# Embedding bag: fifteen tables instead of fourteen go through the one-hot matmul path, and the gather schedule gets its own batch count

A Trainium2 kernel in raw Bass, reviewed for correctness before it was run.

## The reference

~~~python
import numpy as np
import jax
import jax.numpy as jnp
def _softmax(x, axis=-1):
    return jax.nn.softmax(x, axis=axis)
def _gelu(x):
    return jax.nn.gelu(x, approximate=True)
def _silu(x):
    return jax.nn.silu(x)
def _sigmoid(x):
    return jax.nn.sigmoid(x)
def _layernorm(x, axis=-1, eps=1e-05):
    m = jnp.mean(x, axis=axis, keepdims=True)
    v = jnp.var(x, axis=axis, keepdims=True)
    return (x - m) / jnp.sqrt(v + eps)
def _scatter_add(tgt, idx, src, axis=0):
    return tgt.at[idx].add(src)
def _segment_sum(src, seg, n):
    return jax.ops.segment_sum(src, seg, n)
kernel_name = 'mk_rec_standalone_d1_rec_r8_12985b'
def setup_inputs(seed: int=0):
    np.random.seed(seed)
    _w = jnp.asarray
    def _rec_inputs():
        import jax
        import jax.numpy as jnp
        _rk = jax.random.key(seed)
        r_ids = jax.random.randint(jax.random.fold_in(_rk, 1), (512, 32, 20), 0, 12500, jnp.int32)
        r_lengths = jax.random.randint(jax.random.fold_in(_rk, 2), (512, 32), 0, 21, jnp.int32)
        return (r_ids, r_lengths)
    r_ids, r_lengths = _rec_inputs()
    def _L0_rec_setup():
        import jax, jax.numpy as jnp
        import numpy as np
        B, F, V, L, E = (512, 32, 12500, 20, 64)
        key = jax.random.key(seed)
        k1, k2, k3 = jax.random.split(key, 3)
        ids = jax.random.randint(k1, (B, F, L), 0, V, dtype=jnp.int64)
        lengths = jax.random.randint(k2, (B, F), 0, L + 1, dtype=jnp.int64)
        tables = jax.random.normal(k3, (F, V, E), dtype=jnp.float32) * 0.02
        return {'ids': ids, 'lengths': lengths, 'tables': tables}
    _L0_rec_all = _L0_rec_setup()
    _L0_rec_in = {k: v for k, v in _L0_rec_all.items() if k in ('tables',)}
    del _L0_rec_all
    return {'r_ids': r_ids, 'r_lengths': r_lengths, 'L0_rec_tables': _L0_rec_in['tables']}
def reference(r_ids, r_lengths, L0_rec_tables):
    import jax
    import jax.numpy as jnp
    def _L0_rec_ref(ids, lengths, tables):
        import jax, jax.numpy as jnp
        import numpy as np
        B, F, V, L, E = (512, 32, 12500, 20, 64)
        F_, V_, E_ = tables.shape
        Bq, _, L_ = ids.shape
        flat = tables.reshape(F_ * V_, E_)
        offs = jnp.arange(F_, dtype=ids.dtype)[None, :, None] * V_
        emb = flat[ids + offs]
        mask = (jnp.arange(L_) < lengths[..., None]).astype(emb.dtype)
        pooled = jnp.einsum('bfle,bfl->bfe', emb, mask)
        out = pooled.reshape(Bq, F_ * E_)
        return jnp.nan_to_num(out)
    y = _L0_rec_ref(r_ids, r_lengths, L0_rec_tables)
    return y
_drawn_inputs = setup_inputs
def setup_inputs(seed=0):
    import zlib
    import numpy as np
    out = dict(_drawn_inputs(seed))
    spreads = {}
    factors = {}
    for name, (base, spread) in spreads.items():
        noise = np.random.default_rng([zlib.crc32(name.encode()), seed]).standard_normal(out[name].shape)
        drawn = base * np.exp(spread * noise) if base else spread * noise
        out[name] = jnp.asarray(drawn.astype(out[name].dtype))
    for name, factor in factors.items():
        out[name] = (out[name] * factor).astype(out[name].dtype)
    return out
~~~

## The kernel before

This version passed the check below.

~~~python
from contextlib import ExitStack
import concourse.bass as bass
from concourse import mybir
P = 128
M = 14
TRIO = 3
GROUP = 2 * TRIO
SETS = 3
PARTS = 3
CHUNKS = 7
PER_CHUNK = 6
LAG = 3
SLOW = 2
BUFFERS = 4
FIFTH = (0, 2, 1, 3, 4)
UP = (True, True, False, False, True)
BUFFER = (0, 1, 0, 2, 3)
SLOTS = len(BUFFER)
NEXT = ((2, 0), (1, 1), (0, 1), (3, 1), (4, 1))
SKIP = 1 << 22
DMA_SCRATCH = 15 * 1024
FMAX = 3.4028234663852886e38
MAGIC = 12582912.0
ALU = mybir.AluOpType
ACT = mybir.ActivationFunctionType
F32 = mybir.dt.float32
F16 = mybir.dt.float16
BF16 = mybir.dt.bfloat16
I32 = mybir.dt.int32
U8 = mybir.dt.uint8
AX_X = mybir.AxisListType.X
def geometry(B, V):
    J = -(-V // P)
    HALF = B // 2
    return J, HALF, 1 + CHUNKS * PER_CHUNK
def build_embedding_bag(nc, ids, lengths, tables, lookup_ids, lookup_lengths, lookup_place, ramps, triangle,
                        out_counted, out_gathered):
    B, F, L = ids.shape
    _, V, E = tables.shape
    J, HALF, GROUPS = geometry(B, V)
    G = F - M
    BLOCKS = B // P
    TILES = BLOCKS * G
    RANKS = TILES * P
    RECORD = L + 1
    WIDE = J * TRIO
    JC = J // CHUNKS
    CE = JC * E
    PADDED = GROUPS * GROUP
    N = M * 2 * GROUPS
    EXTRA = TILES - M * SLOTS
    TAKES = [M + (1 if k < EXTRA else 0) for k in range(SLOTS)]
    by_fifth = sorted(range(SLOTS), key=lambda k: FIFTH[k])
    FIRST = [sum(TAKES[m] for m in by_fifth[:FIFTH[k]]) for k in range(SLOTS)]
    COLUMN = [sum(TAKES[:k]) for k in range(SLOTS)]
    assert 0 <= EXTRA <= SLOTS and all(UP[:EXTRA]) and J % CHUNKS == 0 and PADDED >= HALF
    assert TRIO * L <= 64 and WIDE <= 512 and HALF == 2 * P and 2 * PARTS * E <= 512
    assert (M - 1) * V + J * P <= F * V and F * V + SKIP < 1 << 24
    table_rows = tables.rearrange("f v e -> (f v) e")
    sorted_records = nc.dram_tensor("sorted_records", (RANKS, RECORD), I32, kind="Internal").ap()
    counted_rows = out_counted.rearrange("(m p) n -> p m n", p=P)
    with ExitStack() as ctx:
        def sb(name, shape, dt):
            return ctx.enter_context(nc.sbuf_tensor(name, shape, dt))
        def psum(name, shape, dt):
            return ctx.enter_context(nc.psum_tensor(name, shape, dt))
        def sem(name):
            return ctx.enter_context(nc.semaphore(name))
        counts = [sb(f"counts{h}", [P, J, PADDED], BF16) for h in range(2)]
        table = sb("table", [P, PARTS, J * E], F32)
        onehot_p = sb("onehot_p", [P, PER_CHUNK // 2 + 1, P, 2], BF16)
        onehot_j = sb("onehot_j", [P, PER_CHUNK + 1, WIDE], BF16)
        ramp = sb("ramp", [P, 2 * P + WIDE], F16)
        place = sb("place", [P, 2], F32)
        p_of = sb("p_of", [P, N], U8)
        p_now = sb("p_now", [P, 2, GROUPS], F16)
        j_of = sb("j_of", [P, N], F16)
        pooled = sb("pooled", [P, BLOCKS * E], F32)
        row_now = sb("row_now", [P, BUFFERS, RECORD], I32)
        rows = sb("rows", [P, BUFFERS, L * E], F32)
        summed = sb("summed", [P, SLOTS * E], F32)
        place_summed = sb("place_summed", [P, SLOTS], I32)
        gathered = sb("gathered", [P, SLOTS * E], F32)
        place_now = sb("place_now", [P, SLOTS], I32)
        depth = sb("depth", [P, TILES], I32)
        arrival = sb("arrival", [P, TILES], I32)
        zero = sb("zero", [P, 1], F32)
        is_nan = sb("is_nan", [P, max(BLOCKS, SLOTS) * E], U8)
        rank = summed[:].bitcast(I32)[:, 0:TILES]
        scratch = counts[1][:].rearrange("p a b -> p (a b)").bitcast(I32)
        at = [0]
        def piece(n, dt=I32):
            at[0] += n
            v = scratch[:, at[0] - n:at[0]]
            return v if dt == I32 else v.bitcast(dt)
        look_id, look_len = piece(N), piece(N)
        work_a, work_b = piece(N, F32), piece(N, F32)
        id_tile = piece(TILES * L).rearrange("p (k n) -> p k n", k=BLOCKS)
        len_tile = piece(TILES)
        first_row = piece(G * L).rearrange("p (f l) -> p f l", l=L)
        position = piece(G * L).rearrange("p (f l) -> p f l", l=L)
        masked = piece(G * L).rearrange("p (f l) -> p f l", l=L)
        value = piece(L + 1)
        last_rank = piece(TILES)
        length = piece(TILES, F32)
        has = piece((L + 1) * TILES, F32)
        until = piece((L + 1) * TILES, F32)
        before = piece(L + 1, F32)
        shift = piece(L + 1, F32)
        below = piece(L + 1, F32)
        rank_f, depth_f, arrival_f = piece(TILES, F32), piece(TILES, F32), piece(TILES, F32)
        halves = piece(P + L + 1).bitcast(F16)
        tri, has_sum, before_h = halves[:, 0:2 * P], halves[:, 2 * P:2 * P + L + 1], halves[:, 2 * P + L + 1:2 * (P + L + 1)]
        record_words = rows[:].rearrange("p s n -> p (s n)").bitcast(I32)[:, (BUFFERS * L * E - TILES * RECORD):]
        records = record_words.rearrange("p (t w) -> p t w", w=RECORD)
        pairs = [psum(f"pairs{s}", [P, 2, 512], F32) for s in range(SETS)]
        sums = [psum(f"sums{h}", [P, 512], F32) for h in range(2)]
        ramps_in = sem("ramps_in")
        lookups_in = sem("lookups_in")
        gather_ids_in = sem("gather_ids_in")
        iotas_done = sem("iotas_done")
        prepared = sem("prepared")
        table_in = [sem(f"table_in{c}") for c in range(CHUNKS)]
        table_landed = sem("table_landed")
        rest_done = sem("rest_done")
        parts_ready = sem("parts_ready")
        table_used = sem("table_used")
        onehots_ready = sem("onehots_ready")
        counted = sem("counted")
        counts_saved = sem("counts_saved")
        sums_done = sem("sums_done")
        sums_read = sem("sums_read")
        p_now_ready = sem("p_now_ready")
        clean_step = sem("clean_step")
        waited = sem("waited")
        pooled_ready = sem("pooled_ready")
        pooled_stored = sem("pooled_stored")
        pooled_free = sem("pooled_free")
        lengths_in = sem("lengths_in")
        length_counts = sem("length_counts")
        ranked = sem("ranked")
        records_ready = sem("records_ready")
        records_out = sem("records_out")
        records_gone = sem("records_gone")
        first_rows_in = sem("first_rows_in")
        depths_ready = sem("depths_ready")
        buffer_zeroed = [sem(f"buffer_zeroed{s}") for s in range(SLOTS)]
        row_now_in = [sem(f"row_now_in{s}") for s in range(SLOTS)]
        gathered_free = sem("gathered_free")
        fill_begun = sem("fill_begun")
        rows_in = [sem(f"rows_in{s}") for s in range(SLOTS)]
        added = sem("added")
        gathered_ready = sem("gathered_ready")
        gathered_stored = sem("gathered_stored")
        def group(f, h, c, i):
            return f * (2 * GROUPS) + c * PER_CHUNK + (h * GROUPS + i + 1)
        def buffer_p(i):
            return (0, 0) if i < 0 else (1 + i // 2, i % 2)
        def pair(h, i):
            return pairs[(h + i + 1) % SETS]
        def tile(b, k):
            return FIRST[k] + b if UP[k] else FIRST[k] + TAKES[k] - 1 - b
        def first_in_buffer(k):
            return BUFFER.index(BUFFER[k]) == k
        def known(n, below):
            return isinstance(n, int) and n < below
        block = ctx.enter_context(nc.Block())
        @block.sync
        def _(sp):
            sp.dma_start(look_id, lookup_ids).then_inc(lookups_in, 16)
            sp.dma_start(look_len, lookup_lengths).then_inc(lookups_in, 16)
            sp.dma_start(ramp[:], ramps).then_inc(ramps_in, 16)
            sp.dma_start(place[:], lookup_place).then_inc(ramps_in, 16)
            sp.sem_inc(pooled_free, 1)
            def load(f, c):
                src = table_rows[bass.ds(f * V, J * P), :].rearrange("(p j) e -> p (j e)", j=J)
                sp.dma_start(table[:, 0, c * CE:(c + 1) * CE], src[:, c * CE:(c + 1) * CE]).then_inc(table_in[c], 16)
            def report(f, c):
                sp.wait_ge(table_in[c], f * 16 + 16)
                sp.sem_inc(table_landed, 1)
            def store(f):
                sp.wait_ge(pooled_ready, f + 1)
                sp.dma_start(counted_rows[:, :, bass.ds(f * E, E)],
                             pooled[:].rearrange("p (m e) -> p m e", e=E)).then_inc(pooled_stored, 16)
                sp.wait_ge(pooled_stored, f * 16 + 16)
                sp.sem_inc(pooled_free, 1)
            for c in range(CHUNKS):
                load(0, c)
            for c in range(CHUNKS):
                report(0, c)
            with sp.Fori(1, M) as f:
                for c in range(CHUNKS):
                    if c < CHUNKS - 1:
                        sp.wait_ge(table_used, (f - 1) * (CHUNKS - 1) + (c + 1))
                    else:
                        sp.wait_ge(sums_done, 2 * f)
                    load(f, c)
                    if c:
                        report(f, c - 1)
                report(f, CHUNKS - 1)
                store(f - 1)
            store(M - 1)
        @block.gpsimd
        def _(pool):
            for out, pattern, base, by in (
                (value, [[1, L + 1]], 0, 0),
                (first_row, [[V, G], [0, L]], M * V, 0),
                (position, [[0, G], [1, L]], 0, 0),
                (records[:, :, L], [[P, TILES]], 0, 1),
            ) + tuple(
                (last_rank[:, COLUMN[k]:COLUMN[k] + TAKES[k]], [[P if UP[k] else -P, TAKES[k]]], tile(0, k) * P + P - 1, 0)
                for k in range(SLOTS)
            ):
                nc.gpsimd.iota(out, pattern=pattern, base=base, channel_multiplier=by).then_inc(iotas_done, 1)
            last_row = pool.to_reg(F * V - 1)
            pool.sem_inc(gathered_free, 1)
            pool.wait_ge(records_ready, 1)
            for t in range(TILES):
                nc.gpsimd.indirect_dma_start(
                    out=sorted_records, out_offset=bass.IndirectOffsetOnAxis(ap=rank[:, t:t + 1], axis=0),
                    in_=records[:, t, :], in_offset=None).then_inc(records_out, 16)
            pool.wait_ge(records_out, 16 * TILES)
            for k in range(SLOTS):
                if first_in_buffer(k):
                    nc.gpsimd.dma_start(row_now[:, BUFFER[k], :],
                                        sorted_records[tile(0, k) * P:(tile(0, k) + 1) * P, :]).then_inc(first_rows_in, 16)
            nc.gpsimd.memset(record_words, 0).then_inc(records_gone, 1)
            pool.wait_ge(records_gone, 1)
            pool.wait_ge(depths_ready, 1)
            pool.wait_ge(first_rows_in, 16 * BUFFERS)
            def gather(b, k):
                pool.wait_ge(buffer_zeroed[k], b + 1)
                refills = b if first_in_buffer(k) else b + 1
                if not known(refills, 1):
                    pool.wait_ge(row_now_in[k], refills * 16)
                pool.sem_inc(fill_begun, 1)
                n = pool.value_load(depth[0:1, bass.ds(b + COLUMN[k], 1)], min_val=1, max_val=L)
                with ExitStack() as deeper:
                    for l in range(L):
                        if l:
                            deeper.enter_context(pool.If(n > l))
                        nc.gpsimd.indirect_dma_start(
                            out=rows[:, BUFFER[k], l * E:(l + 1) * E], out_offset=None, in_=table_rows,
                            in_offset=bass.IndirectOffsetOnAxis(ap=row_now[:, BUFFER[k], l:l + 1], axis=0),
                            bounds_check=last_row, oob_is_err=False).then_inc(rows_in[k], 16)
            def put(b, slots):
                pool.wait_ge(gathered_ready, b + 1)
                pool.sem_inc(fill_begun, 1)
                for k in range(slots):
                    nc.gpsimd.indirect_dma_start(
                        out=out_gathered, out_offset=bass.IndirectOffsetOnAxis(ap=place_now[:, k:k + 1], axis=0),
                        in_=gathered[:, k * E:(k + 1) * E], in_offset=None).then_inc(gathered_stored, 16)
            def free_gathered(b):
                pool.wait_ge(gathered_stored, (b + 1) * (16 * SLOTS))
                pool.sem_inc(gathered_free, 1)
            for k in range(SLOTS):
                gather(0, k)
            with pool.Fori(1, M) as b:
                gather(b, 0)
                gather(b, 1)
                put(b - 1, SLOTS)
                gather(b, 2)
                gather(b, 3)
                free_gathered(b - 1)
                gather(b, 4)
            put(M - 1, SLOTS)
            for k in range(EXTRA):
                gather(M, k)
            free_gathered(M - 1)
            put(M, EXTRA)
            pool.wait_ge(gathered_stored, 16 * TILES)
        @block.scalar
        def _(act):
            act.dma_start(len_tile.rearrange("p (k f) -> p k f", k=BLOCKS),
                          lengths[:, M:F].rearrange("(k p) f -> p k f", p=P)).then_inc(lengths_in, 16)
            act.dma_start(tri, triangle).then_inc(lengths_in, 16)
            act.dma_start(id_tile, ids[:, M:F, :].rearrange("(k p) f l -> p k (f l)", p=P)).then_inc(gather_ids_in, 16)
            def save_counts(f, h, c, i):
                g = PER_CHUNK * c + (i + 1)
                act.wait_ge(counted, group(f, h, c, i) + 1)
                dst = counts[h][:, :, bass.ds(g * GROUP, GROUP)].rearrange("p j (t b) -> p t j b", t=2)
                src = pair(h, i)[:, :, 0:WIDE].rearrange("p t (j b) -> p t j b", b=TRIO)
                nc.scalar.activation(dst, src, ACT.Copy).then_inc(counts_saved, 1)
            def refill(b, k):
                act.wait_ge(added, b * SLOTS + (k + 1))
                n, later = NEXT[k]
                act.dma_start(row_now[:, BUFFER[k], :],
                              sorted_records[bass.ds(tile(b + later, n) * P, P), :]).then_inc(row_now_in[n], 16)
                nc.scalar.activation(rows[:, BUFFER[k], :], zero[:].to_broadcast([P, L * E]),
                                     ACT.Copy).then_inc(buffer_zeroed[n], 1)
            def feature(f, first):
                for h in range(2):
                    save_counts(f, h, 0, -1)
                    turns = {0: ((0, 2), (2, CHUNKS)), 1: ((0, 1), (1, CHUNKS - SLOW + 1), (CHUNKS - SLOW + 1, CHUNKS))}[h]
                    slots = {0: ((0,), ()), 1: ((1,), (2,), (3, 4))}[h]
                    for (lo, hi), ks in zip(turns, slots):
                        with act.Fori(lo, hi) as c:
                            for i in range(PER_CHUNK):
                                save_counts(f, h, c, i)
                        if not first:
                            for k in ks:
                                refill(f - 1, k)
            feature(0, True)
            with act.Fori(1, M) as f:
                feature(f, False)
            for k in range(SLOTS):
                if NEXT[k][1] == 0 or NEXT[k][0] < EXTRA:
                    refill(M - 1, k)
        @block.tensor
        def _(pe):
            def count(f, h, c, i):
                n = group(f, h, c, i)
                pe.wait_ge(onehots_ready, n + 1)
                free = n - (SETS - 2 if h == 0 and c == 0 and i < 1 else SETS - 1)
                if not known(free, 1):
                    pe.wait_ge(counts_saved, free)
                k, x = buffer_p(i)
                for t in range(2):
                    last = nc.tensor.matmul(pair(h, i)[:, t, 0:WIDE], onehot_p[64 * t:64 * t + 64, k, :, x],
                                            onehot_j[64 * t:64 * t + 64, i + 1, :], start=True, stop=True)
                last.then_inc(counted, 1)
            parts = table[:].bitcast(BF16).rearrange("p t (j e x) -> p t j e x", e=E, x=2)
            def multiply(h, j0, j1):
                for j in range(j0, j1):
                    for k in range(HALF // P):
                        last = nc.tensor.matmul(sums[h][:, k * PARTS * E:(k + 1) * PARTS * E],
                                                counts[h][:, j, k * P:(k + 1) * P], parts[:, :, j, :, 1],
                                                start=(j == 0 and k == 0), stop=(j == J - 1), skip_group_check=True)
                if j1 == J:
                    last.then_inc(sums_done, 1)
                elif h == 1 and j1 % JC == 0:
                    last.then_inc(table_used, 1)
            def phase(f, h, with_counts=True, with_products=True):
                if with_counts:
                    count(f, h, 0, -1)
                if with_products:
                    pe.wait_ge(counts_saved, group(f, h, 0, -1))
                    free = 2 * f + (h - 1)
                    if not known(free, 1):
                        pe.wait_ge(sums_read, free)
                for c in range(CHUNKS):
                    for i in range(PER_CHUNK):
                        if with_counts:
                            count(f, h, c, i)
                        if with_products:
                            if h == 1 and i == 0:
                                pe.wait_ge(parts_ready, f * CHUNKS + (c + 1))
                            multiply(1 - h, c * JC + i * JC // PER_CHUNK, c * JC + (i + 1) * JC // PER_CHUNK)
            pe.wait_ge(length_counts, 1)
            at_rank = pairs[0][:, 0, 0:L + 1]
            nc.tensor.matmul(at_rank, tri[:, 0:P], has_sum, start=True, stop=False)
            nc.tensor.matmul(at_rank, tri[:, P:2 * P], before_h, start=False, stop=True)
            nc.tensor.matmul(pairs[0][:, 1, 0:L + 1], tri[:, P:2 * P], before_h, start=True, stop=True).then_inc(ranked, 1)
            phase(0, 0, with_products=False)
            phase(0, 1)
            with pe.Fori(1, M) as f:
                for h in range(2):
                    phase(f, h)
            phase(M, 0, with_counts=False)
        @block.vector
        def _(dve):
            done = [0]
            def step(ins):
                done[0] += 1
                ins.then_inc(prepared, 1)
                dve.wait_ge(prepared, done[0])
            def rows_of_block(k):
                idx = records[:, k * G:(k + 1) * G, 0:L]
                lens = len_tile[:, k * G:(k + 1) * G].unsqueeze(2).to_broadcast([P, G, L])
                nc.vector.tensor_tensor(masked, position, lens, ALU.is_ge)
                step(nc.vector.tensor_tensor(idx, id_tile[:, k, :].rearrange("p (f l) -> p f l", l=L), first_row, ALU.add))
                step(nc.vector.scalar_tensor_tensor(out=idx, in0=masked, scalar=float(SKIP), in1=idx,
                                                    op0=ALU.mult, op1=ALU.add))
            def by_value(x):
                return x.rearrange("p (v t) -> p v t", t=TILES)
            def over_tiles(x):
                return x.unsqueeze(2).to_broadcast([P, L + 1, TILES])
            def count_lengths():
                step(nc.vector.tensor_scalar(length, len_tile, 0.0, float(L), ALU.max, ALU.min))
                step(nc.vector.tensor_tensor(by_value(has), length.unsqueeze(1).to_broadcast([P, L + 1, TILES]),
                                             over_tiles(value), ALU.is_equal))
                step(nc.vector.tensor_tensor_scan(until, has, has, 0.0, ALU.add, ALU.max))
                ends = by_value(until)[:, :, TILES - 1]
                nc.vector.memset(before[:, 0:1], 0.0)
                step(nc.vector.tensor_copy(before[:, 1:L + 1], ends[:, 0:L]))
                nc.vector.tensor_copy(before_h, before)
                nc.vector.tensor_tensor(has_sum, ends, before, ALU.subtract).then_inc(length_counts, 1)
            def rank_bags():
                dve.wait_ge(ranked, 1)
                step(nc.vector.scalar_tensor_tensor(out=shift, in0=pairs[0][:, 0, 0:L + 1], scalar=-1.0, in1=before,
                                                    op0=ALU.add, op1=ALU.subtract))
                nc.vector.tensor_copy(below, pairs[0][:, 1, 0:L + 1])
                step(nc.vector.tensor_tensor(by_value(until), by_value(until), over_tiles(shift), ALU.add))
                step(nc.vector.tensor_tensor(until, until, has, ALU.mult))
                step(nc.vector.tensor_reduce(out=rank_f, in_=until.rearrange("p (v t) -> p t v", t=TILES),
                                             axis=AX_X, op=ALU.add))
                nc.vector.tensor_copy(rank, rank_f).then_inc(records_ready, 1)
            def find_depths():
                fits = has[:, 0:TILES * L].rearrange("p (t l) -> p t l", l=L)
                step(nc.vector.tensor_tensor(fits, below[:, 1:L + 1].unsqueeze(1).to_broadcast([P, TILES, L]),
                                             last_rank.unsqueeze(2).to_broadcast([P, TILES, L]), ALU.is_le))
                step(nc.vector.tensor_reduce(out=depth_f, in_=fits, axis=AX_X, op=ALU.add))
                step(nc.vector.tensor_scalar(depth_f, depth_f, 1.0, None, ALU.max))
                for k in range(SLOTS):
                    mine = slice(COLUMN[k], COLUMN[k] + TAKES[k])
                    nc.vector.tensor_tensor_scan(arrival_f[:, mine], depth_f[:, mine], depth_f[:, mine], 0.0, ALU.add, ALU.max)
                step(nc.vector.tensor_copy(depth[:], depth_f))
                step(nc.vector.tensor_scalar(arrival[:], arrival_f, 16.0, None, ALU.mult))
                dve.sem_inc(depths_ready, 1)
            def columns_of_lookups():
                step(nc.vector.tensor_scalar(work_a, look_id, 1.0 / J, 0.5 / J - 0.5, ALU.mult, ALU.add))
                step(nc.vector.tensor_scalar(work_b, work_a, MAGIC, MAGIC, ALU.add, ALU.subtract))
                nc.vector.tensor_copy(p_of[:], work_b)
                step(nc.vector.scalar_tensor_tensor(out=work_a, in0=work_b, scalar=-float(J), in1=look_id,
                                                    op0=ALU.mult, op1=ALU.add))
                step(nc.vector.tensor_scalar(work_b, work_a, float(TRIO), place[:, 1:2], ALU.mult, ALU.add))
                step(nc.vector.scalar_tensor_tensor(out=j_of[:], in0=look_len, scalar=place[:, 0:1], in1=work_b,
                                                    op0=ALU.is_gt, op1=ALU.mult))
            ramp_twice = ramp[:, 0:2 * P].rearrange("p (n x) -> p n x", x=2)
            def onehots(f, h, c, i):
                n = group(f, h, c, i)
                free = n - (PER_CHUNK - 2) if i % 2 == 0 else n - (PER_CHUNK - 1)
                if not known(free, 1):
                    dve.wait_ge(counted, free)
                k, x = buffer_p(i)
                if i < 0:
                    nc.vector.tensor_scalar(onehot_p[:, k, :, x], ramp_twice[:, :, 0], p_of[:, bass.ds(n, 1)], None,
                                            ALU.is_equal)
                elif x == 0:
                    mine = p_now[:, h, bass.ds(c * PER_CHUNK + (i + 1), 2)]
                    nc.vector.tensor_tensor(onehot_p[:, k, :, :], ramp_twice,
                                            mine.unsqueeze(1).to_broadcast([P, P, 2]), ALU.is_equal)
                nc.vector.tensor_scalar(onehot_j[:, i + 1, :], ramp[:, 2 * P:], j_of[:, bass.ds(n, 1)], None,
                                        ALU.is_equal).then_inc(onehots_ready, 1)
            def start_half(f, h):
                nc.vector.tensor_copy(p_now[:, h, :], p_of[:, bass.ds(group(f, h, 0, -1), GROUPS)]).then_inc(p_now_ready, 1)
                onehots(f, h, 0, -1)
                dve.wait_ge(p_now_ready, 2 * f + (h + 1))
                dve.sem_inc(waited, 1)
            def upper_halves(t):
                return table[:, t, :].bitcast(BF16).rearrange("p (n x) -> p n x", x=2)[:, :, 1]
            def cut_rest(f, c, part, parts, k):
                sl = bass.ds(c * CE + part * CE // parts, CE // parts)
                if part == 0:
                    dve.wait_ge(table_landed, f * CHUNKS + c + 1)
                nc.vector.tensor_tensor(table[:, 1, sl], table[:, 0, sl], upper_halves(0)[:, sl],
                                        ALU.subtract).then_inc(rest_done, 1)
            def cut_low(f, c, part, parts, k):
                sl = bass.ds(c * CE + part * CE // parts, CE // parts)
                dve.wait_ge(rest_done, f * (CHUNKS + SLOW) + k + 1)
                cut = nc.vector.tensor_tensor(table[:, 2, sl], table[:, 1, sl], upper_halves(1)[:, sl], ALU.subtract)
                if part == parts - 1:
                    cut.then_inc(parts_ready, 1)
            def nan_to_num(y, x, k):
                w = x.shape[1]
                nc.vector.tensor_tensor(is_nan[:, 0:w], x, x, ALU.not_equal).then_inc(clean_step, 1)
                nc.vector.tensor_scalar(y, x, FMAX, -FMAX, ALU.min, ALU.max).then_inc(clean_step, 1)
                dve.wait_ge(clean_step, k * 2 + 2)
                dve.sem_inc(waited, 1)
                return nc.vector.copy_predicated(y, is_nan[:, 0:w], zero[:].to_broadcast([P, w]))
            def read_sums(f, h):
                dve.wait_ge(sums_done, 2 * f + (h + 1))
                if h == 0:
                    dve.wait_ge(pooled_free, f + 1)
                nc.vector.tensor_reduce(
                    out=pooled[:, 2 * h * E:2 * (h + 1) * E].rearrange("p (k e) -> p k e", e=E),
                    in_=sums[h][:, 0:2 * PARTS * E].rearrange("p (k t e) -> p k e t", t=PARTS, e=E),
                    axis=AX_X, op=ALU.add).then_inc(sums_read, 1)
            def clean_pooled(f, uses):
                dve.wait_ge(sums_read, 2 * f + 3)
                nan_to_num(pooled[:], pooled[:], uses).then_inc(pooled_ready, 1)
            def add_rows(b, k):
                rows_then = dve.value_load(arrival[0:1, bass.ds(b + COLUMN[k], 1)], min_val=16, max_val=16 * L * (M + 1))
                dve.wait_ge(rows_in[k], rows_then)
                nc.vector.tensor_reduce(out=summed[:, k * E:(k + 1) * E],
                                        in_=rows[:, BUFFER[k], :].rearrange("p (l e) -> p e l", e=E),
                                        axis=AX_X, op=ALU.add)
                nc.vector.tensor_copy(place_summed[:, k:k + 1], row_now[:, BUFFER[k], L:L + 1]).then_inc(added, 1)
            def clean_gathered(b, slots, uses):
                dve.wait_ge(added, b * SLOTS + slots)
                dve.wait_ge(gathered_free, b + 1)
                nc.vector.tensor_copy(place_now[:, 0:slots], place_summed[:, 0:slots])
                nan_to_num(gathered[:, 0:slots * E], summed[:, 0:slots * E], uses).then_inc(gathered_ready, 1)
            def chunk(f, h, c, *cut):
                for i in range(PER_CHUNK):
                    onehots(f, h, c, i)
                    if cut and i == 1:
                        cut_rest(f, *cut)
                    if cut and i == 4:
                        cut_low(f, *cut)
            def feature(f, first):
                start_half(f, 0)
                if first:
                    for c in range(LAG):
                        chunk(f, 0, c)
                else:
                    chunk(f, 0, 0)
                    add_rows(f - 1, 0)
                    with dve.Fori(1, LAG) as c:
                        chunk(f, 0, c)
                    read_sums(f - 1, 0)
                with dve.Fori(0, SLOW) as c:
                    chunk(f, 0, c * 2 + LAG, c, 0, 2, c * 2)
                    chunk(f, 0, c * 2 + (LAG + 1), c, 1, 2, c * 2 + 1)
                if first:
                    find_depths()
                else:
                    add_rows(f - 1, 1)
                start_half(f, 1)
                with dve.Fori(0, CHUNKS - SLOW) as c:
                    chunk(f, 1, c, c + SLOW, 0, 1, c + 2 * SLOW)
                if not first:
                    add_rows(f - 1, 2)
                    read_sums(f - 1, 1)
                with dve.Fori(CHUNKS - SLOW, CHUNKS) as c:
                    chunk(f, 1, c)
                if not first:
                    clean_pooled(f - 1, f * 2 - 2)
                    add_rows(f - 1, 3)
                    add_rows(f - 1, 4)
                    clean_gathered(f - 1, SLOTS, f * 2 - 1)
            nc.vector.memset(zero[:], 0.0)
            for s in range(BUFFERS):
                n = min(L * E, BUFFERS * L * E - TILES * RECORD - s * L * E)
                if n > 0:
                    nc.vector.memset(rows[:, s, 0:n], 0.0)
            dve.wait_ge(iotas_done, 4 + SLOTS)
            dve.wait_ge(lengths_in, 32)
            count_lengths()
            dve.wait_ge(gather_ids_in, 16)
            for k in range(BLOCKS):
                rows_of_block(k)
            rank_bags()
            for k in range(SLOTS):
                if first_in_buffer(k):
                    dve.sem_inc(buffer_zeroed[k], 1)
            dve.sem_inc(sums_read, 1)
            dve.wait_ge(ramps_in, 32)
            dve.wait_ge(lookups_in, 32)
            columns_of_lookups()
            feature(0, True)
            with dve.Fori(1, M) as f:
                feature(f, False)
            for k in range(SLOTS):
                add_rows(M - 1, k)
            clean_gathered(M - 1, SLOTS, 2 * M - 2)
            for k in range(EXTRA):
                add_rows(M, k)
            clean_gathered(M, EXTRA, 2 * M - 1)
            for h in range(2):
                read_sums(M - 1, h)
            clean_pooled(M - 1, 2 * M)
def kernel(r_ids, r_lengths, L0_rec_tables):
    import numpy as np
    import concourse.bacc as bacc
    from concourse.bass_utils import run_bass_kernel_spmd
    ids, lengths, tables = (np.ascontiguousarray(a) for a in (r_ids, r_lengths, L0_rec_tables))
    B, F, L = ids.shape
    _, V, E = tables.shape
    J, HALF, GROUPS = geometry(B, V)
    TILES = B // P * (F - M)
    def by_group(a):
        padded = np.zeros((2, GROUPS * GROUP, M, L), a.dtype)
        padded[:, :HALF] = a.reshape(2, HALF, M, L)
        there = np.zeros((2, 64, M, 2, GROUPS), a.dtype)
        there[:, :TRIO * L] = padded.reshape(2, GROUPS, 2, TRIO, M, L).transpose(2, 3, 5, 4, 0, 1).reshape(
            2, TRIO * L, M, 2, GROUPS)
        return there.reshape(P, M * 2 * GROUPS)
    place = np.zeros((2, 64, 2), np.float32)
    place[:, :, 0] = 1 << 20
    place[:, :TRIO * L, 0] = np.arange(TRIO * L) % L
    place[:, :TRIO * L, 1] = 1 + np.arange(TRIO * L) // L
    ramps = np.concatenate([np.arange(2 * P) // 2, 1 + np.arange(J * TRIO)]).astype(np.float16)
    arrays = {
        "ids": ids,
        "lengths": lengths,
        "tables": tables,
        "lookup_ids": by_group(ids[:, :M]),
        "lookup_lengths": by_group(np.broadcast_to(lengths[:, :M, None], (B, M, L))),
        "lookup_place": place.reshape(P, 2),
        "ramps": np.tile(ramps, (P, 1)),
        "triangle": np.concatenate([np.triu(np.ones((P, P)), 1), np.ones((P, P))], axis=1).astype(np.float16),
    }
    nc = bacc.Bacc("TRN2", target_bir_lowering=False, num_devices=1, dynamic_dma_scratch_size=DMA_SCRATCH)
    args = [nc.dram_tensor(n, a.shape, mybir.dt.from_np(a.dtype), kind="ExternalInput").ap()
            for n, a in arrays.items()]
    args.append(nc.dram_tensor("out_counted", (B, M * E), F32, kind="ExternalOutput").ap())
    args.append(nc.dram_tensor("out_gathered", (TILES * P, E), F32, kind="ExternalOutput").ap())
    build_embedding_bag(nc, *args)
    got = run_bass_kernel_spmd(nc, [arrays], core_ids=[0]).results[0]
    tiles = got["out_gathered"].reshape(B // P, F - M, P, E).transpose(0, 2, 1, 3).reshape(B, (F - M) * E)
    return np.concatenate([got["out_counted"], tiles], axis=1)
~~~

## The change

The change moves one more table from the indirect-DMA gather path to the counting-matmul path by raising `M` from 14 to 15. That leaves 68 tiles of bags to gather. The gather batches no longer match the matmul features one for one, so `FULL` and `EXTRA` now describe 13 full batches of five slots and a last batch of three. Pool, ScalarE and VectorE loops run to the batch count, and the features beyond it are unrolled with only the gather work that remains.

~~~diff
--- before.py
+++ after.py
@@ -1,9 +1,9 @@
 from contextlib import ExitStack
 import concourse.bass as bass
 from concourse import mybir
 P = 128
-M = 14
+M = 15
 TRIO = 3
 GROUP = 2 * TRIO
 SETS = 3
 PARTS = 3
@@ -47,14 +47,14 @@
     JC = J // CHUNKS
     CE = JC * E
     PADDED = GROUPS * GROUP
     N = M * 2 * GROUPS
-    EXTRA = TILES - M * SLOTS
-    TAKES = [M + (1 if k < EXTRA else 0) for k in range(SLOTS)]
+    FULL, EXTRA = TILES // SLOTS, TILES % SLOTS
+    TAKES = [FULL + (1 if k < EXTRA else 0) for k in range(SLOTS)]
     by_fifth = sorted(range(SLOTS), key=lambda k: FIFTH[k])
     FIRST = [sum(TAKES[m] for m in by_fifth[:FIFTH[k]]) for k in range(SLOTS)]
     COLUMN = [sum(TAKES[:k]) for k in range(SLOTS)]
-    assert 0 <= EXTRA <= SLOTS and all(UP[:EXTRA]) and J % CHUNKS == 0 and PADDED >= HALF
+    assert 0 < EXTRA and M - 2 <= FULL <= M and J % CHUNKS == 0 and PADDED >= HALF
     assert TRIO * L <= 64 and WIDE <= 512 and HALF == 2 * P and 2 * PARTS * E <= 512
     assert (M - 1) * V + J * P <= F * V and F * V + SKIP < 1 << 24
     table_rows = tables.rearrange("f v e -> (f v) e")
     sorted_records = nc.dram_tensor("sorted_records", (RANKS, RECORD), I32, kind="Internal").ap()
@@ -252,23 +252,24 @@
                         in_=gathered[:, k * E:(k + 1) * E], in_offset=None).then_inc(gathered_stored, 16)
             def free_gathered(b):
                 pool.wait_ge(gathered_stored, (b + 1) * (16 * SLOTS))
                 pool.sem_inc(gathered_free, 1)
-            for k in range(SLOTS):
-                gather(0, k)
-            with pool.Fori(1, M) as b:
-                gather(b, 0)
-                gather(b, 1)
-                put(b - 1, SLOTS)
-                gather(b, 2)
-                gather(b, 3)
-                free_gathered(b - 1)
-                gather(b, 4)
-            put(M - 1, SLOTS)
-            for k in range(EXTRA):
-                gather(M, k)
-            free_gathered(M - 1)
-            put(M, EXTRA)
+            def batch(b, slots, first=False):
+                for k in range(slots):
+                    if k == 2 and not first:
+                        put(b - 1, SLOTS)
+                    if k == 4 and not first:
+                        free_gathered(b - 1)
+                    gather(b, k)
+                if not first and slots < 3:
+                    put(b - 1, SLOTS)
+                if not first and slots < SLOTS:
+                    free_gathered(b - 1)
+            batch(0, SLOTS, first=True)
+            with pool.Fori(1, FULL) as b:
+                batch(b, SLOTS)
+            batch(FULL, EXTRA)
+            put(FULL, EXTRA)
             pool.wait_ge(gathered_stored, 16 * TILES)
         @block.scalar
         def _(act):
             act.dma_start(len_tile.rearrange("p (k f) -> p k f", k=BLOCKS),
@@ -287,26 +288,32 @@
                 act.dma_start(row_now[:, BUFFER[k], :],
                               sorted_records[bass.ds(tile(b + later, n) * P, P), :]).then_inc(row_now_in[n], 16)
                 nc.scalar.activation(rows[:, BUFFER[k], :], zero[:].to_broadcast([P, L * E]),
                                      ACT.Copy).then_inc(buffer_zeroed[n], 1)
-            def feature(f, first):
+            def feature(f, served):
                 for h in range(2):
                     save_counts(f, h, 0, -1)
                     turns = {0: ((0, 2), (2, CHUNKS)), 1: ((0, 1), (1, CHUNKS - SLOW + 1), (CHUNKS - SLOW + 1, CHUNKS))}[h]
                     slots = {0: ((0,), ()), 1: ((1,), (2,), (3, 4))}[h]
                     for (lo, hi), ks in zip(turns, slots):
                         with act.Fori(lo, hi) as c:
                             for i in range(PER_CHUNK):
                                 save_counts(f, h, c, i)
-                        if not first:
-                            for k in ks:
+                        for k in ks:
+                            if served and (not isinstance(f, int) or refilled(f - 1, k)):
                                 refill(f - 1, k)
-            feature(0, True)
-            with act.Fori(1, M) as f:
-                feature(f, False)
-            for k in range(SLOTS):
-                if NEXT[k][1] == 0 or NEXT[k][0] < EXTRA:
-                    refill(M - 1, k)
+            def refilled(b, k):
+                n, later = NEXT[k]
+                return b < TAKES[k] and b + later < TAKES[n]
+            feature(0, False)
+            with act.Fori(1, min(M, FULL)) as f:
+                feature(f, True)
+            for f in range(min(M, FULL), M):
+                feature(f, True)
+            for b in range(M - 1, FULL + 1):
+                for k in range(SLOTS):
+                    if refilled(b, k):
+                        refill(b, k)
         @block.tensor
         def _(pe):
             def count(f, h, c, i):
                 n = group(f, h, c, i)
@@ -469,9 +476,9 @@
             def clean_pooled(f, uses):
                 dve.wait_ge(sums_read, 2 * f + 3)
                 nan_to_num(pooled[:], pooled[:], uses).then_inc(pooled_ready, 1)
             def add_rows(b, k):
-                rows_then = dve.value_load(arrival[0:1, bass.ds(b + COLUMN[k], 1)], min_val=16, max_val=16 * L * (M + 1))
+                rows_then = dve.value_load(arrival[0:1, bass.ds(b + COLUMN[k], 1)], min_val=16, max_val=16 * L * (FULL + 1))
                 dve.wait_ge(rows_in[k], rows_then)
                 nc.vector.tensor_reduce(out=summed[:, k * E:(k + 1) * E],
                                         in_=rows[:, BUFFER[k], :].rearrange("p (l e) -> p e l", e=E),
                                         axis=AX_X, op=ALU.add)
@@ -487,39 +494,42 @@
                     if cut and i == 1:
                         cut_rest(f, *cut)
                     if cut and i == 4:
                         cut_low(f, *cut)
-            def feature(f, first):
+            def feature(f, slots):
+                first = isinstance(f, int) and f == 0
                 start_half(f, 0)
                 if first:
                     for c in range(LAG):
                         chunk(f, 0, c)
                 else:
                     chunk(f, 0, 0)
-                    add_rows(f - 1, 0)
+                    if slots > 0:
+                        add_rows(f - 1, 0)
                     with dve.Fori(1, LAG) as c:
                         chunk(f, 0, c)
                     read_sums(f - 1, 0)
                 with dve.Fori(0, SLOW) as c:
                     chunk(f, 0, c * 2 + LAG, c, 0, 2, c * 2)
                     chunk(f, 0, c * 2 + (LAG + 1), c, 1, 2, c * 2 + 1)
                 if first:
                     find_depths()
-                else:
+                elif slots > 1:
                     add_rows(f - 1, 1)
                 start_half(f, 1)
                 with dve.Fori(0, CHUNKS - SLOW) as c:
                     chunk(f, 1, c, c + SLOW, 0, 1, c + 2 * SLOW)
                 if not first:
-                    add_rows(f - 1, 2)
+                    if slots > 2:
+                        add_rows(f - 1, 2)
                     read_sums(f - 1, 1)
                 with dve.Fori(CHUNKS - SLOW, CHUNKS) as c:
                     chunk(f, 1, c)
                 if not first:
                     clean_pooled(f - 1, f * 2 - 2)
-                    add_rows(f - 1, 3)
-                    add_rows(f - 1, 4)
-                    clean_gathered(f - 1, SLOTS, f * 2 - 1)
+                    for k in range(3, slots):
+                        add_rows(f - 1, k)
+                    clean_gathered(f - 1, slots, f * 2 - 1)
             nc.vector.memset(zero[:], 0.0)
             for s in range(BUFFERS):
                 n = min(L * E, BUFFERS * L * E - TILES * RECORD - s * L * E)
                 if n > 0:
@@ -537,20 +547,23 @@
             dve.sem_inc(sums_read, 1)
             dve.wait_ge(ramps_in, 32)
             dve.wait_ge(lookups_in, 32)
             columns_of_lookups()
-            feature(0, True)
-            with dve.Fori(1, M) as f:
-                feature(f, False)
-            for k in range(SLOTS):
-                add_rows(M - 1, k)
-            clean_gathered(M - 1, SLOTS, 2 * M - 2)
-            for k in range(EXTRA):
-                add_rows(M, k)
-            clean_gathered(M, EXTRA, 2 * M - 1)
+            feature(0, 0)
+            with dve.Fori(1, min(M, FULL + 1)) as f:
+                feature(f, SLOTS)
+            for f in range(FULL + 1, M):
+                feature(f, EXTRA)
+            uses = 2 * M - 2
+            for b in range(M - 1, FULL + 1):
+                slots = SLOTS if b < FULL else EXTRA
+                for k in range(slots):
+                    add_rows(b, k)
+                clean_gathered(b, slots, uses)
+                uses += 1
             for h in range(2):
                 read_sums(M - 1, h)
-            clean_pooled(M - 1, 2 * M)
+            clean_pooled(M - 1, uses)
 def kernel(r_ids, r_lengths, L0_rec_tables):
     import numpy as np
     import concourse.bacc as bacc
     from concourse.bass_utils import run_bass_kernel_spmd
~~~

## The check

The check is the build for the chip, then a run in the instruction-level simulator with its race detector on. The run must end, and the outputs must be finite and agree with the reference within bounds. The ways it can end:

A. it passes
B. a data race: two accesses to the same memory (SBUF, PSUM or DRAM) that nothing orders, a PSUM bank conflict among them
C. a semaphore race: a wait that different increments can meet, or an increment or clear that is not ordered with a wait and can change what the wait sees
D. deadlock or hang: instructions wait on each other for ever, whether the build finds the cycle, the simulator stops, or the run times out
E. NaN or inf turns up in an output or on the way
F. wrong values: finite, but they differ from the reference by more than the check allows
G. a read of memory that was never written or still holds another tile's data, or an access out of bounds
H. the build refuses the kernel: no space, an operand or instruction that the hardware rules do not allow, or a check of the builder such as low-precision accumulation
I. the chip stops the program with an error

## The review, before the run

With `M = 15`: G = 17, TILES = 68, FULL = 13, EXTRA = 3, TAKES = [14, 14, 14, 13, 13], COLUMN = [0, 14, 28, 42, 55], FIRST = [0, 28, 14, 42, 55]. The new assert holds, since 13 <= 13 <= 15.

**Refills, the riskiest part.** `refilled(b, k)` allows these b:
- k=0 (into slot 2): 0..13
- k=1: 0..12
- k=2 (into slot 0): 0..12
- k=3 and k=4: 0..11

`act.Fori(1, min(M, FULL))` gives f = 1..12, so b = 0..11, where every slot is legal. Unrolled f=13 refills k = 0, 1, 2. Unrolled f=14 refills only k = 0. The tail `range(14, 14)` is empty.

Against the waits:
- `gather(13, 0)` needs `row_now_in[0]` >= 208 and `buffer_zeroed[0]` >= 14. It gets 13·16 and 1+13.
- `gather(13, 1)` is the same.
- `gather(13, 2)` needs 14·16 and 14, and gets exactly 14 refills.
- `gather(12, 3)` and `gather(12, 4)` need 12·16 and 13, and get 12 and 1+12.

**Pool order.** Loop trips 1..12 keep the old order. `batch(13, 3)` runs gather 0, gather 1, `put(12)`, gather 2, `free_gathered(12)`, then `put(13, 3)`. `free_gathered(12)` waits for 1040 = 13·80. The final wait is 1088 = 1040 + 48.

**VectorE.** f = 1..13 adds b = 0..12 with five slots. `feature(14, 3)` adds b = 13 for three slots. The tail loop is empty.
- `added` reaches 65 + 3 = 68, which `clean_gathered(13, 3)` awaits. `refill(13, 0)` awaits 66.
- `gathered_free` reaches 14, and the last clean waits for 14.
- `clean_step` uses run 0..27, then 28 for `clean_pooled(14, uses)`, with no gap.

**Circular waits.** `add_rows(13, 2)` needs `gather(13, 2)`, which needs `refill(13, 0)`. ScalarE issues that after chunks 0 and 1 of feature 14. It follows `add_rows(13, 0)`, which VectorE runs after chunk 0. VectorE goes on to chunks 1 and 2 without depending on slot 2. `put(12)` needs only the end of feature 13. No cycle.

**The dropped `all(UP[:EXTRA])`.** Slot 2 descends and now has an extra tile. `tile(b, 2)` = 27 − b covers 27..14, and the `last_rank` iota starts at 27·128 + 127 with step −128. Tile numbers, depths and records agree. `max_val=16 * L * (FULL + 1)` = 4480 covers 14 tiles of depth 20.

**Integer `f` in unrolled features.** `known(free, 1)` omits a wait only for values below 1. At f=14 all are large, so the waits stay. `first` is true only for literal 0.

**Buffers in flight.** `refill` still waits on `added`, which follows the `rows_in` wait and the reads of `rows` and `row_now`. `place_now` and `gathered` are rewritten only after `gathered_free`.

**Space, the place that deserves the least trust.** `N` grows to 1290, so `p_of` and `j_of` grow by 258 bytes while `depth` and `arrival` shrink by 32. The tensors sum to 213,022 bytes per partition, or about 213,280 if padded to 32. The Trainium skill's SBUF page gives 224 KiB; less the 15 KiB scratch that is 214,016. It fits with some 700 bytes left. `p_of` is now 1290 bytes, not a multiple of four, so the later fp32 tensors rely on the allocator aligning starts.

The setup scratch takes 11,037 of 12,642 words. `records` takes 1428 of 5120 words, and the head memsets cover 3692.

**Other indices.** The last `p_of` slice ends at 1247 + 43 = 1290. Table reads end at row 187,544 of 400,000. The host's `F - M` reshape matches record numbers t·128 + p. PSUM use is unchanged at eight banks. The arithmetic of both paths is unchanged.

Chances: A 91%, B 2%, C 1%, D 2%, E 0.5%, F 1%, G 0.5%, H 1.5%, I 0.5%.

Forecast: A

## The result

The version failed with a data race.

~~~text
RaceCondition: Single-core race (core 0)
WRITE(is_nan) without proper synchronization with prior op READ(is_nan) which is DVE instruction #2553, but this WRITE is only synchronized with DVE instructions through #2552.
Prior Instruction I-6781 : DVE CopyPredicated out=[dt.float32@pooled_set:[[256, 128], [1, 256]]] in=[dt.uint8@is_nan_set:[[320, 128], [1, 256]], dt.float32@zero_set:[[1, 128], [0, 256]]]  update:S[pooled_ready]++1
Current Instruction I-6785 : DVE TensorTensor out=[dt.uint8@is_nan_set:[[320, 128], [1, 192]]] in=[dt.float32@summed_set:[[320, 128], [1, 192]], dt.float32@summed_set:[[320, 128], [1, 192]]] op=AluOpType.not_equal  update:S[clean_step]++1
~~~

## The repair

A later version passed the same check. Against the failing version:

~~~diff
--- before.py
+++ after.py
@@ -528,6 +528,7 @@
                     clean_pooled(f - 1, f * 2 - 2)
                     for k in range(3, slots):
                         add_rows(f - 1, k)
+                    dve.wait_ge(pooled_ready, f)
                     clean_gathered(f - 1, slots, f * 2 - 1)
             nc.vector.memset(zero[:], 0.0)
             for s in range(BUFFERS):
~~~

## Why

The fault is a lost ordering on `is_nan`, the scratch mask that both cleaning steps share. `nan_to_num` first writes `is_nan[:, 0:w]` with `ALU.not_equal`. It ends with `copy_predicated`, which reads the mask. Its own wait, `dve.wait_ge(clean_step, k * 2 + 2)`, covers the two instructions before that last one but not the last one itself. The completion of `copy_predicated` is signalled on `pooled_ready` or `gathered_ready`, and VectorE waited on neither.

The old `feature` covered the gap by its order of work. After `clean_pooled(f - 1, f * 2 - 2)` came `add_rows(f - 1, 3)` and `add_rows(f - 1, 4)`. Each increments `added` on an instruction later than the `copy_predicated`. `clean_gathered` opens with `dve.wait_ge(added, b * SLOTS + slots)`, so with five slots it waited for an increment carried by an instruction after the mask's reader. That wait was written for `summed`, but it also protected `is_nan`.

The change makes those calls conditional with `for k in range(3, slots):`. With `M = 15`, FULL is 13 and EXTRA is 3, so `for f in range(FULL + 1, M):` runs once, as `feature(14, 3)`. There `range(3, 3)` is empty. VectorE's order at the end of that feature is:

1. `add_rows(13, 2)`, which brings `added` to 13·5 + 3 = 68.
2. `read_sums(13, 1)` and the last `Fori` of chunks.
3. `clean_pooled(13, 26)`, ending in `copy_predicated`.
4. `clean_gathered(13, 3, 27)`, whose wait for `added` >= 68 was already met in step 1.

The other wait, `gathered_free` >= 14, rests on the stores of batch 12, so it does not reach this `copy_predicated` either.

The message fits. The reader is 256 wide, which is BLOCKS·E = 4·64, and updates `pooled_ready`. The writer is 192 wide, which is 3·64, so `slots` is 3. Only `feature(14, 3)` has that width, because the tail loop `range(M - 1, FULL + 1)` is `range(14, 14)`. From I-6781 to I-6785 there is room for exactly the two waits and the `place_now` copy. The detector reports order only through #2552, one instruction short of the reader. That agrees with `clean_step` being the last wait that covers anything recent.

The repair is one line, `dve.wait_ge(pooled_ready, f)`, before `clean_gathered`. `clean_pooled(f - 1, ...)` brings `pooled_ready` to f, and that increment sits on the `copy_predicated` itself. The wait therefore orders the mask's rewrite after its read, which cures the race. In trips f = 1 to 13 the wait is redundant, because `add_rows(f - 1, 4)` still precedes the `added` wait. The opposite handover, from `clean_gathered` to the next `clean_pooled`, needs nothing: `dve.wait_ge(sums_read, 2 * f + 3)` waits for a `read_sums` issued after it.

The repaired version differs in that line alone and passes. The rest of the change, refills and pool schedule included, is therefore not at fault. What the failing version would have computed past this point is not shown.

## On a chip

Harm on a chip is not shown. The Trainium skill's VectorE page measures stale data for a same-engine read after write with no semaphore, and says one intervening VectorE instruction removes it. This is a write after a read, which that page does not measure, and the `place_now` copy stands between the two, so the evidence here is the checker's objection alone.

## The review in hindsight

The review missed the fault and gave B 2%. The step that stopped short reads "`added` reaches 65 + 3 = 68, which `clean_gathered(13, 3)` awaits." The count is right, but where that last increment sits among VectorE's instructions was not asked. In `feature(14, 3)` it belongs to `add_rows(13, 2)`, ahead of `clean_pooled`, so the wait is stale by the time it runs.

The paragraph on buffers in flight lists `rows`, `row_now`, `place_now` and `gathered`. It leaves out `is_nan`, the one buffer written by both `clean_pooled` and `clean_gathered`. `nan_to_num` shows that its last instruction, the reader of the mask, comes after its only wait.

The review treated `clean_step` as settled by "no gap" in the uses, which checks values and not which instruction they cover. Listing the VectorE instructions between the two `nan_to_num` calls for `slots = 3` would have shown that none carries an increment waited on. The least trust went to SBUF space, which caused no failure.

## What to carry to other kernels

When a change makes work conditional, find out which waits relied on that work's increments for ordering beyond their stated purpose. A wait does not cover an instruction issued after the one that carries the increment, so check the position of the last increment in the engine's order as well as its value. Follow every scratch buffer shared by two calls of one helper, and see whether anything waits for the helper's last reader before the next call writes. Do this for the shortened trip too, since the full trips can be safe through a wait that the shortened trip finds already met.
